# A change to a kernel

A Trainium2 kernel in raw Bass. Each change is traced through the code before it is run; then its result is given, and at the end why.

## The inputs

The reference program's inputs, by name, type and shape:

~~~text
L0_attn_x: float32 [4, 512, 512]
L0_attn_wq: float32 [512, 4096]
L0_attn_wk: float32 [512, 1024]
L0_attn_wv: float32 [512, 1024]
L0_attn_wo: float32 [4096, 512]
L0_ffn_weight: float32 [512, 512]
L0_ffn_scale_param: float32 [512]
L0_c: float32 [4, 512]
L0_wmod: float32 [512, 3072]
L1_attn_Wq: float32 [512, 512]
L1_attn_bq: float32 [512]
L1_attn_Wk: float32 [512, 512]
L1_attn_bk: float32 [512]
L1_attn_Wv: float32 [512, 512]
L1_attn_bv: float32 [512]
L1_attn_Wo: float32 [512, 512]
L1_attn_bo: float32 [512]
L1_ffn_route_w: float32 [8, 512]
L1_ffn_A: float32 [8, 16, 512]
L1_ffn_Bw: float32 [8, 512, 16]
L1_c: float32 [4, 512]
L1_wmod: float32 [512, 3072]
~~~

## The kernel

This version passes the check below. Parts that the changes do not touch are left out, as marked.

~~~python
from contextlib import ExitStack
import numpy as np
import concourse.bass as bass
from concourse import mybir
F32 = mybir.dt.float32
F32R = mybir.dt.float32r
BF16 = mybir.dt.bfloat16
I32 = mybir.dt.int32
ALU = mybir.AluOpType
ACT = mybir.ActivationFunctionType
AX = mybir.AxisListType
P = 128
B, T, D = 4, 512, 512
KT = D // P
HB = 2
NT = HB * T // P
TT = T // P
G, R0, HD = 8, 4, 128
H1, D1 = 32, 16
# ... lines 20 to 42 left out
class Stage:
# ... lines 44 to 47 left out
    def sb(self, name, shape, dt=F32):
        return self.ctx.enter_context(self.nc.sbuf_tensor(f"{self.name}_{name}", shape, dt))
    def ps(self, name, shape):
        return self.ctx.enter_context(self.nc.psum_tensor(f"{self.name}_{name}", shape, F32))
    def sem(self, name):
        s = self.ctx.enter_context(self.nc.semaphore(f"{self.name}_{name}", num=FIRST_SEM + len(self.sems)))
        self.sems.append(s.num)
        return s
# ... lines 56 to 61 left out
def stage_modulation(nc, held, a):
    with Stage(nc, "mod") as st:
# ... lines 64 to 74 left out
        sp = st.sb("sp", [P, KT])
        rs = st.sb("rs", [P, KT])
        pr = [st.ps(f"pr{i}", [B, D]) for i in range(NCH)]
        pc = [st.ps(f"pc{l}", [P, 4, KT, B]) for l in range(2)]
# ... lines 79 to 89 left out
        with nc.Block() as block:
            @block.sync
            def _(sp_):
                for l, c in enumerate((a["c0T"], a["c1T"])):
                    sp_.dma_start(cT[:, :, l * B:(l + 1) * B],
                                  c.rearrange("(k p) b -> p k b", p=P)).then_inc(c_in, 16)
                for l, m in enumerate((a["wmod0"], a["wmod1"])):
# ... lines 97 to 115 left out
            def _(pe):
                pe.wait_ge(silu_done, 1)
                for l in range(2):
                    for k in range(KT):
                        pe.wait_ge(wm_in[l][k], 16)
                        for i in range(NCH):
                            if l and k == 0:
                                pe.wait_ge(row_out, i + 1)
                            mm = pe.matmul(pr[i][:], silu[:, k, l * B:(l + 1) * B], wm[l][:, k, i * D:(i + 1) * D],
                                           start=(k == 0), stop=(k == KT - 1))
                            if k == KT - 1:
                                mm.then_inc(row_full, 1)
                pe.wait_ge(const_in, 16)
                for l in range(2):
                    pe.wait_ge(row_out, (l + 1) * NCH)
                    for ci, c in enumerate(COLS):
                        for m in range(KT):
                            mm = pe.transpose(pc[l][:, ci, m, :], row[:, l, c, m * P:(m + 1) * P], held.ident[0:B, 0:B])
                    mm.then_inc(col_full, 1)
            @block.vector
            def _(dve):
# ... lines 137 to 144 left out
                nc.vector.tensor_reduce(rs[:], w[:], AX.X, ALU.add, apply_absolute_value=True).then_inc(silu_step, 1)
# ... lines 146 to 158 left out
                for l in range(2):
                    dve.wait_ge(col_full, l + 1)
                    for ci in range(4):
                        nc.vector.tensor_scalar(held.modT[:, l, ci, :, :], pc[l][:, ci, :, :],
                                                float(ci % 2), None, ALU.add).then_inc(held_done, 1)
class SignWeights:
    def __init__(self, ctx, nc, a):
        sb = lambda n, s, dt=F32: ctx.enter_context(nc.sbuf_tensor(n, s, dt))
        self.nc, self.a = nc, a
        self.wT, self.sgn, self.rs = sb("sign_raw", [P, KT, D]), sb("sgn", [P, KT, D], F32R), sb("rs", [P, D])
    def sems(self, st):
        self.came, self.signed = st.sem("came"), st.sem("signed")
    def load(self, act):
        act.dma_start(self.wT[:], self.a["w_signT"].rearrange("(k p) n -> p k n", p=P)).then_inc(self.came, 16)
        act.dma_start(self.rs[:], self.a["row_scale"].rearrange("(o d) -> o d", o=1).to_broadcast([P, D])).then_inc(self.came, 16)
    def his(self, act):
        act.wait_ge(self.came, 32)
        for k in range(KT):
            self.nc.scalar.activation(self.sgn[:, k], self.wT[:, k], ACT.Sign).then_inc(self.signed, 1)
    def los(self, pool):
        pass
QKV_ORDER = (1, 0, 2)
class QkvWeights:
# ... lines 182 to 196 stand in the diff
        act.wait_ge(self.b_came, 48)
        for i in QKV_ORDER:
            act.wait_ge(self.came[i], 16)
            for k in range(KT):
                self.nc.scalar.copy(self.wh[:, i, k], self.raw[:, i, k]).then_inc(self.hi, 1)
    def lo_part(self, i, k):
        return self.nc.gpsimd.tensor_tensor(self.wl[:, i, k], self.raw[:, i, k], self.wh[:, i, k].bitcast(F32), ALU.subtract)
    def los(self, pool):
        for k in range(KT):
            pool.wait_ge(self.hi, k + 1)
            self.lo_part(QKV_ORDER[0], k).then_inc(self.lo, 1)
class OutWeights:
    def __init__(self, ctx, nc, a):
        sb = lambda n, s, dt=F32: ctx.enter_context(nc.sbuf_tensor(n, s, dt))
        self.a = a
# ... lines 212 to 220 left out
        sb = lambda n, s, dt=F32: ctx.enter_context(nc.sbuf_tensor(n, s, dt))
# ... lines 222 to 232 left out
class OutGates:
    def __init__(self, ctx, nc, a, half):
        sb = lambda n, s, dt=F32: ctx.enter_context(nc.sbuf_tensor(n, s, dt))
        self.a, self.half = a, half
        self.ga, self.gb = sb("out_ga", [P, HB, D]), sb("out_gb", [P, HB, D])
    def sems(self, st):
        self.came = st.sem("gates_came")
    def load(self, eng):
        for which, gate in ((2, self.ga), (3, self.gb)):
            for b in range(HB):
                eng.dma_start(gate[:, b, :], self.a["gates"][which, bass.ds(self.half * HB + b, 1), :].to_broadcast([P, D])
                              ).then_inc(self.came, 16)
    def landed(self, sp):
        sp.wait_ge(self.came, 16 * 2 * HB)
def load_gates(eng, held, a, which, half, sem):
    for b in range(HB):
        eng.dma_start(held.gate[:, b, :], a["gates"][which, bass.ds(half * HB + b, 1), :].to_broadcast([P, D])).then_inc(sem, 16)
    eng.wait_ge(sem, 16 * HB)
def stage_norm(nc, held, a, layer, which, half, residual=None, weights=None, ahead=None, later=()):
    with Stage(nc, f"ln{layer}{which}") as st:
        x, y, hh, hl = held.x, held.y, held.hh, held.hl
        xn = st.sb("xn", [P, NT, D])
        hf = st.sb("hf", [P, HB * KT, T])
# ... lines 256 to 261 left out
        pT = [st.ps(f"pT{i}", [P, T]) for i in range(HB * KT)]
        x_in = [st.sem(f"x_in{b}") for b in range(HB)]
        gate_in = st.sem("gate_in")
        own_gated, gated, x_new, stat_done, newton = (st.sem(n) for n in ("own_gated", "gated", "x_new", "stat_done", "newton"))
        xn_done, turned, scaled = (st.sem(n) for n in ("xn_done", "turned", "scaled"))
# ... lines 267 to 276 left out
        with nc.Block() as block:
            @block.sync
            def _(sp):
                for b in range(HB):
                    if residual is None:
                        sp.dma_start(x[:, b * TT:(b + 1) * TT, :],
                                     a["x"][bass.ds(half * HB * T + b * T, T), :].rearrange("(j p) d -> p j d", p=P)
# ... lines 284 to 289 left out
            def _(pool):
# ... lines 291 to 294 left out
                if weights:
                    for n, (what, i) in enumerate(FIRST_PARTS):
# ... lines 297 to 300 left out
                for k in range(KT):
                    pool.wait_ge(act_hi, k + 1)
                    nc.gpsimd.tensor_tensor(hl[:, k, 0:T], hf[:, k, :], hh[:, k, 0:T].bitcast(F32), ALU.subtract).then_inc(pool_lo, 1)
                for k in range(2):
                    pool.wait_ge(dve_hi, k + 1)
                    nc.gpsimd.tensor_tensor(hl[:, k, T:2 * T], hf[:, KT + k, :], hh[:, k, T:2 * T].bitcast(F32),
                                            ALU.subtract).then_inc(pool_lo, 1)
            @block.vector
            def _(dve):
# ... lines 310 to 314 left out
                def normalise(b):
                    tiles, s = range(b * TT, (b + 1) * TT), slice(b * TT, (b + 1) * TT)
                    for j in tiles:
                        if residual is None:
                            dve.wait_ge(x_in[b], 16)
                            nc.vector.bn_stats(stats[:, j, :], x[:, j, :]).then_inc(stat_done, 1)
                            continue
# ... lines 322 to 326 left out
                        nc.vector.tensor_tensor(x[:, j, :], x[:, j, :], y[:, j, :], ALU.add).then_inc(x_new, 1)
# ... lines 328 to 334 left out
                    link(nc.vector.tensor_scalar(v, mv[:, s, 1], EPS, None, ALU.add))
                    link(nc.vector.tensor_scalar(t.bitcast(I32), v.bitcast(I32), 1, None, ALU.logical_shift_right))
                    link(nc.vector.tensor_scalar(r.bitcast(I32), t.bitcast(I32), -1.0, float(MAGIC), ALU.mult, ALU.add))
                    for _ in range(NEWTON):
                        link(nc.vector.tensor_tensor(t, r, r, ALU.mult))
                        link(nc.vector.tensor_tensor(t, t, v, ALU.mult))
                        link(nc.vector.tensor_scalar(t, t, -0.5, 1.5, ALU.mult, ALU.add))
# ... lines 342 to 347 left out
                for b in range(HB):
                    normalise(b)
                for k in range(KT):
                    dve.wait_ge(scaled, KT + k + 1)
                    nc.vector.tensor_copy(hh[:, k, T:2 * T], hf[:, KT + k, :]).then_inc(dve_hi, 1)
                for k in range(2, KT):
                    dve.wait_ge(dve_hi, k + 1)
                    nc.vector.tensor_tensor(hl[:, k, T:2 * T], hf[:, KT + k, :], hh[:, k, T:2 * T].bitcast(F32),
                                            ALU.subtract).then_inc(dve_lo, 1)
            @block.tensor
            def _(pe):
                for b in range(HB):
                    for j in range(TT):
                        pe.wait_ge(xn_done, b * TT + j + 1)
                        for k in range(KT):
                            mm = pe.transpose(pT[b * KT + k][:, j * P:(j + 1) * P], xn[:, b * TT + j, k * P:(k + 1) * P],
                                              held.ident)
                    mm.then_inc(turned, 1)
            @block.scalar
            def _(act):
                if weights:
                    act.wait_ge(x_in[HB - 1], 16)
# ... lines 370 to 379 left out
                for b in range(HB):
                    act.wait_ge(turned, b + 1)
                    for k in range(KT):
                        i = b * KT + k
                        nc.scalar.activation(hf[:, i, :], pT[i][:], ACT.Identity,
                                             bias=held.modh[:, layer, ci, k, b:b + 1],
                                             scale=held.modh[:, layer, ci + 1, k, b:b + 1]).then_inc(scaled, 1)
                    if b == 0:
                        for k in range(KT):
                            act.wait_ge(scaled, k + 1)
                            nc.scalar.copy(hh[:, k, 0:T], hf[:, k, :]).then_inc(act_hi, 1)
def stage_half_mod(nc, held, half):
    with Stage(nc, "hm") as st:
        done = st.sem("done")
        with nc.Block() as block:
            @block.vector
            def _(dve):
                nc.vector.tensor_copy(held.modh[:].rearrange("p l c k b -> p (l c k) b"),
                                      held.modT[:].rearrange("p l c k b -> p (l c k) b")[:, :, bass.ds(half * HB, HB)]
                                      ).then_inc(done, 1)
class GroupWeights:
    def __init__(self, ctx, nc, a):
        sb = lambda n, s, dt=F32: ctx.enter_context(nc.sbuf_tensor(n, s, dt))
# ... lines 403 to 408 left out
    def load_qkv(self, eng, sem, g):
        QW = R0 * HD
        eng.dma_start(self.raw_q[:], self.a["wq"][:, bass.ds(g * QW, QW)].rearrange("(k p) n -> p k n", p=P)).then_inc(sem, 16)
        eng.dma_start(self.raw_kv[:], self.a["wkv"][:, :, bass.ds(g * HD, HD)].rearrange("w (k p) n -> p w k n", p=P)).then_inc(sem, 16)
    def load_o(self, eng, sem, g):
        QW = R0 * HD
        eng.dma_start(self.raw_o[:], self.a["wo"][bass.ds(g * QW, QW), :].rearrange("(h p) n -> p h n", p=P)).then_inc(sem, 16)
    def parts(self, what, i):
        if what == "q":
            s = slice(i * HD, (i + 1) * HD)
# ... lines 419 to 422 left out
    def split_hi(self, what, i):
        raw, hi, lo = self.parts(what, i)
        return self.nc.scalar.copy(hi, raw)
    def split_lo(self, what, i):
        raw, hi, lo = self.parts(what, i)
        return self.nc.gpsimd.tensor_tensor(lo, raw, hi.bitcast(F32), ALU.subtract)
FIRST_PARTS = [("kv", 0), ("q", 0), ("kv", 1), ("q", 1), ("q", 2), ("q", 3)]
GB = 8
UNITS = GB * HB
# ... lines 432 to 439 left out
ROPE = [e for e, (kind, _) in enumerate(PROJ) if kind != "V"]
# ... lines 441 to 449 left out
def weight_splits():
    at = [[] for _ in range(NH)]
    for i in range(R0):
        at[i // 2].append(("o", i, 0, None))
    for gr in range(GB):
        n0 = 2 * R0 * gr
        used = lambda kind, i: PROJ.index((kind, i))
        at[n0 + 2].append(("kv", 0, gr + 1, used("K", 2 * gr + 1)))
        at[n0 + 3].append(("kv", 1, gr + 1, used("V", 2 * gr + 1)))
        for i in range(R0):
            at[n0 + 3 + i if i < 3 else n0 + 6].append(("q", i, gr + 1, used("Q", n0 + R0 + i)))
        if gr + 1 < GB:
            for i in range(R0):
                at[n0 + 8 + i].append(("o", i, gr + 1, 4 * (4 * gr + 2 + i // 2) + 3))
# ... lines 464 to 466 left out
def stage_groups(nc, held, a, wts, g):
    QS = HD ** -0.5
    with Stage(nc, "gqa") as st:
        hh, hl, y = held.hh, held.hl, held.y
# ... lines 471 to 478 left out
        full = [st.sb(f"full{i}", [P, T]) for i in range(2)]
# ... lines 480 to 486 left out
        pj = st.ps("pj", [P, T])
        pS = [st.ps(f"pS{i}", [P, T]) for i in range(3)]
        pT = [st.ps(f"pT{i}", [P, T]) for i in range(2)]
        pO, pW = st.ps("pO", [P, T]), st.ps("pW", [P, D])
# ... lines 491 to 507 left out
        def split_no(what, i, group):
            return next(n for n, s in enumerate(SPLIT_LIST) if s[:3] == (what, i, group)) + 1
        def last_split(kinds, group):
            return max(n for n, s in enumerate(SPLIT_LIST) if s[0] in kinds and s[2] == group) + 1
        def step_e(n, slot):
            return [e for e in STEP_PROJ[n] if n and (PROJ[e][0] == "Q") == (slot == 0)]
        with nc.Block() as block:
# ... lines 515 to 525 left out
            def _(pe):
# ... lines 527 to 532 left out
                def project(e):
# ... lines 534 to 538 left out
                    b, group = u % HB, u // HB
                    if group:
                        pe.wait_ge(w_lo, split_no(*(("q", i % R0) if kind == "Q" else ("kv", int(kind == "V"))), group))
                    t = slice(b * T, (b + 1) * T)
                    n = 0
                    for k in range(KT):
                        if kind == "Q":
                            c = slice((i % R0) * HD, (i % R0 + 1) * HD)
                            wh, wl = wts.qh[:, k, c], wts.ql[:, k, c]
                        else:
                            w = int(kind == "V")
                            wh, wl = wts.kvh[:, w, k, :], wts.kvl[:, w, k, :]
                        for wp, hp in ((wh, hh), (wh, hl), (wl, hh)):
                            mm = pe.matmul(bank[e][:], wp, hp[:, k, t], start=(n == 0), stop=(n == 3 * KT - 1))
                            n += 1
                    mm.then_inc(proj_full, 1)
                def turn_values(u):
# ... lines 556 to 558 left out
                    for j in range(TT):
                        mm = pe.transpose(pT[1][:, j * P:(j + 1) * P], vt[:, j * P:(j + 1) * P], held.ident)
                    mm.then_inc(v_turned, 1)
                def scores(n):
# ... lines 563 to 565 left out
                    for s, tiles in enumerate(S_OF):
                        if n:
                            pe.wait_ge(max_done, 4 * (n - 1) + (2, 3, 4)[s])
                        for i in tiles:
                            w, c = (i + 1) * P, S_AT[i][1]
                            t = slice(i * P, (i + 1) * P)
# ... lines 572 to 575 left out
                            mm = pe.matmul(out, ql[r][:, t], kh[u % 2][:, 0:wide], start=False, stop=True)
                        mm.then_inc(s_full, 1)
                def turn(n, jobs):
                    for k, js in jobs:
# ... lines 580 to 585 left out
                        for j in js:
                            for i in range(j, TT):
                                c = PT_OFF[j] - PT_CHUNK[k][0] + (i - j) * P
                                mm = pe.transpose(pT[k % 2][:, c:c + P],
                                                  prob[n % 2][:, P_OFF[i] + j * P:P_OFF[i] + (j + 1) * P], held.ident)
                        mm.then_inc(pt_full, 1)
                def weigh(n):
# ... lines 593 to 600 left out
                    for j in range(TT):
                        pe.wait_ge(pt_lo, 3 * n + PT_OF[j] + 1)
                        w = max((TT - j) * P, NARROW)
                        v = slice(j * P, (j + 1) * P)
                        end = PT_OFF[j] + (TT - j) * P
                        pc = slice(end - w, end)
                        for vp, pp in ((vh, pth), (vh, ptl), (vl, pth)):
                            mm = pe.matmul(pO[:, T - w:], vp[u % 2][:, v], pp[:, pc], start=(m == 0), stop=(m == 11))
                            m += 1
                    mm.then_inc(o_full, 1)
                def out_proj(d):
# ... lines 612 to 614 left out
                    if i == 0:
                        pe.wait_ge(o_lo, 2 * pair + 2)
                        pe.wait_ge(w_lo, split_no("o", (2 * pair + 1) % R0, pair // (R0 * HB // 2)))
                    if d:
                        pe.wait_ge(w_added, d if wbank(d) is wbank(d - 1) else d - 1)
                    t = slice(i * P, (i + 1) * P)
                    m = 0
                    for h in (2 * pair, 2 * pair + 1):
                        for op, wp in ((oh, wts.oh), (oh, wts.ol), (ol, wts.oh)):
                            mm = pe.matmul(wbank(d)[:], op[h % 4][:, t], wp[:, h % R0, :], start=(m == 0), stop=(m == 5))
                            m += 1
                    mm.then_inc(w_full, 1)
# ... lines 627 to 653 left out
            def _(act):
# ... lines 655 to 673 left out
                def exps(n):
                    r = n % 2
                    for s, tiles in enumerate(S_OF):
# ... lines 677 to 679 left out
                        for i in tiles:
                            p = prob[r][:, P_OFF[i]:P_OFF[i] + (i + 1) * P]
                            ins = nc.scalar.activation(p, p, ACT.Exp, scale=-1.0,
                                                       bias=nmax[r][:, i:i + 1], accum_out=den[r][:, i:i + 1])
# ... lines 684 to 724 left out
            def _(dve):
                def leave(e):
# ... lines 727 to 732 left out
                    nc.vector.scalar_tensor_tensor(full[r % 2][:], bank[e][:], scale, held.cosT, ALU.mult,
# ... lines 734 to 737 left out
                def rope_parts(e):
# ... lines 739 to 747 left out
                    dst = kh[i % 2] if kind == "K" else qh[i % 2]
                    nc.vector.tensor_copy(dst[:], full[r % 2][:]).then_inc(rope_hi, 1)
                def maxes(n):
# ... lines 751 to 754 left out
                    for s, tiles in enumerate(S_OF):
                        dve.wait_ge(s_full, 3 * n + s + 1)
                        for i in tiles:
                            w, c = (i + 1) * P, S_AT[i][1]
                            nc.vector.tensor_tensor_reduce(prob[r][:, P_OFF[i]:P_OFF[i] + w], pS[s][:, c:c + w],
                                                           held.mask[:, T - w:T], -1.0, LARGEST, ALU.add, ALU.min,
# ... lines 761 to 775 left out
                def add(d):
# ... lines 777 to 779 left out
                    j = (d // (2 * TT)) % HB * TT + d % TT
                    nc.vector.tensor_tensor(y[:, j, :], wbank(d)[:], y[:, j, :], ALU.add).then_inc(w_added, 1)
# ... lines 782 to 792 left out
                for n in range(NH):
# ... lines 794 to 810 left out
                    if n >= 2:
                        add(2 * (n - 2))
# ... lines 813 to 818 left out
                    if n >= 2:
                        add(2 * (n - 2) + 1)
                for d in range(NTILES - TT, NTILES):
                    add(d)
            @block.gpsimd
            def _(pool):
                def rope(e):
# ... lines 826 to 833 left out
                    nc.gpsimd.tensor_tensor(full[r % 2][:], full[r % 2][:], rot[r % 2][:], ALU.add).then_inc(roped, 1)
                def rope_lo_part(e):
# ... lines 836 to 841 left out
                    nc.gpsimd.tensor_tensor(lo[:], full[r % 2][:], hi[:].bitcast(F32), ALU.subtract).then_inc(rope_lo, 1)
# ... lines 843 to 857 left out
def stage_sign_ffn(nc, held, a, signs, half):
    with Stage(nc, "ffn0") as st:
# ... lines 860 to 864 left out
        ps = [st.ps(f"ps{i}", [P, D]) for i in range(NT)]
        full, scaled, clipped, equal, zeroed, marked, put = (st.sem(n) for n in (
            "full", "scaled", "clipped", "equal", "zeroed", "marked", "put"))
        gate_in = st.sem("gate_in")
        with nc.Block() as block:
# ... lines 870 to 873 left out
            def _(pe):
                for j in range(NT):
                    for k in range(KT):
                        for n, hp in enumerate((held.hh, held.hl)):
                            mm = pe.matmul(ps[j][:], hp[:, k, j * P:(j + 1) * P], sgn[:, k, :],
                                           start=(k == 0 and n == 0), stop=(k == KT - 1 and n == 1))
                    mm.then_inc(full, 1)
            @block.vector
            def _(dve):
# ... lines 883 to 886 left out
                for j in range(NT):
                    dve.wait_ge(full, j + 1)
                    nc.vector.tensor_tensor(z[:, j], ps[j][:], rs[:], ALU.mult).then_inc(scaled, 1)
                    dve.wait_ge(scaled, j + 1)
                    nc.vector.tensor_tensor(same[:, j], z[:, j], z[:, j], ALU.is_equal).then_inc(equal, 1)
                    nc.vector.tensor_scalar(clip[:, j], z[:, j], LIMIT, -LIMIT, ALU.min, ALU.max).then_inc(clipped, 1)
                    nc.vector.tensor_scalar(wild[:, j], z[:, j], 0.0, 0.0, ALU.mult, ALU.not_equal).then_inc(marked, 1)
                    if j >= 2:
                        replace(j - 2)
                replace(NT - 2)
                replace(NT - 1)
            @block.gpsimd
            def _(pool):
                for j in range(NT):
                    pool.wait_ge(clipped, j + 1)
                    pool.wait_ge(equal, j + 1)
                    nc.gpsimd.tensor_tensor(clip[:, j], clip[:, j], same[:, j], ALU.mult).then_inc(zeroed, 1)
LO = 32
# ... lines 905 to 911 stand in the diff
        ps = [st.ps(f"ps{i}", [P, T]) for i in range(8)]
        w_lo, b_scaled, full, left, turned = (st.sem(n) for n in ("w_lo", "b_scaled", "full", "left", "turned"))
        stored = [st.sem(f"stored{i}") for i in range(NB)]
        bo, bg = st.sb("bo", [P, D]), st.sb("bg", [P, HB, D])
        k_zeroed, bo_in, bias_gated, biased = (st.sem(n) for n in ("k_zeroed", "bo_in", "bias_gated", "biased"))
# ... lines 917 to 922 stand in the diff
                sp.dma_start(bo[:], a["b1o"].rearrange("(o d) -> o d", o=1).to_broadcast([P, D])).then_inc(bo_in, 16)
                for n, (w, b, m) in enumerate(items):
# ... lines 925 to 937 stand in the diff
                    if n >= 8:
                        if n - 8 < FIRST_V:
                            pe.wait_ge(left, n - 7)
                        else:
                            pe.wait_ge(turned, n - 7)
# ... lines 943 to 964 stand in the diff
                                         scale=D1 ** -0.5 if w == 0 else 1.0).then_inc(left, 1)
# ... lines 966 to 980 stand in the diff
                    for k in range(KT):
                        ws.lo_part(w, k).then_inc(w_lo, 1)
                nc.gpsimd.memset(kd0[:], 0.0).then_inc(k_zeroed, 1)
                pool.wait_ge(bo_in, 16)
                for b in range(HB):
                    nc.gpsimd.tensor_tensor(bg[:, b], bo[:], gates.ga[:, b], ALU.mult).then_inc(bias_gated, 1)
                for j in range(NT):
                    pool.wait_ge(bias_gated, j // TT + 1)
                    nc.gpsimd.tensor_tensor(held.x[:, j, :], held.x[:, j, :], bg[:, j // TT], ALU.add).then_inc(biased, 1)
VW = D1 + 1
UB = 4
LU = LO // UB
LC = 4
TC = 4 * LC
CU = LU // LC
UNITS1 = UB * HB
ROWS = 4 * D1
CHUNKS = UNITS1 * CU
LAG = 4
BEHIND = 6
FIRST_O = CHUNKS
FIRST_R = CHUNKS + 2
def stage_heads_and_finish(nc, held, a, kd0, out, ws, gates, half):
    with Stage(nc, "tail") as st:
        NR, NS, NO, NK, NV = 4, 2, 3, 4, 3
# ... lines 1006 to 1012 stand in the diff
        top = [st.sb(f"top{i}", [P, TC, 1]) for i in range(NR)]
        rden = [st.sb(f"rden{i}", [P, LC, 4, 1]) for i in range(2)]
        o = [st.sb(f"o{b}", [P, D1, 4, LO]) for b in range(HB)]
        at = st.sb("at", [P, KT, T])
        yg = [st.sb(f"yg{i}", [P, D]) for i in range(2)]
        xn = st.sb("xn", [P, TT, D])
        hf = st.sb("hf", [P, TT, KT, P])
        stats, mv = st.sb("stats", [P, NT, 6]), st.sb("mv", [P, NT, 2])
        var, rstd, step = st.sb("var", [P, NT]), st.sb("rstd", [P, NT]), st.sb("step", [P, NT])
        hs, wt, wtT = st.sb("hs", [P, TT, NA]), st.sb("wt", [P, TT, NE * R1]), st.sb("wtT", [P, T])
        best_v, best = st.sb("best_v", [P, TT, 1]), st.sb("best", [P, TT, 1])
        rank, route = st.sb("rank", [P, TT, NE]), st.sb("route", [P, TT, NE])
        zg = [st.sb(f"zg{i}", [P, D]) for i in range(2)]
        pS = [st.ps(f"pS{i}", [P, TC, H1]) for i in range(NS)]
        pO = [st.ps(f"pO{i}", [P, LC, 4, VW]) for i in range(NO)]
        pG = [st.ps(f"pG{i}", [P, D]) for i in range(8 - NS - NO)]
        qk_in = [st.sem(f"qk_in{u}") for u in range(UNITS1)]
        v_in = [st.sem(f"v_in{u}") for u in range(UNITS1)]
        k_zeroed = st.sem("k_zeroed")
        v_zeroed, ones = [st.sem(f"v_zeroed{i}") for i in range(NV)], [st.sem(f"ones{i}") for i in range(NV)]
        s_full, copied, top_done, shifted, exp_done, masked, turned = (st.sem(n) for n in (
            "s_full", "copied", "top_done", "shifted", "exp_done", "masked", "turned"))
        pv_full, recip, o_left = st.sem("pv_full"), st.sem("recip"), st.sem("o_left")
        at_in = [[st.sem(f"at_in{b}{j}") for j in range(TT)] for b in range(HB)]
# ... lines 1037 to 1040 left out
        w_turned, w_left, z_full, z_gated, added, stored = (st.sem(n) for n in (
            "w_turned", "w_left", "z_full", "z_gated", "added", "stored"))
        NEWTON = 3
        HALF = CHUNKS // HB
# ... lines 1045 to 1063 left out
                pe.wait_ge(w_left, i + 1)
            if was == "u":
                pe.wait_ge(z_gated, i + 1)
        def rows(u):
            return slice(ROWS * (u % 2), ROWS * (u % 2) + ROWS)
        def load_scores(eng, u):
            b, ls, i = u // UB, slice(u % UB * LU, u % UB * LU + LU), u % NK // 2
            eng.dma_start(qq[i][rows(u)], a["qp"][b, :, :, ls, :].rearrange("j d l x -> (j d) l x")).then_inc(qk_in[u], 16)
            if u == 2:
                eng.wait_ge(k_zeroed, 1)
            for j in range(4):
                p0 = ROWS * (u % 2) + D1 * j
                eng.dma_start(kd[i][p0:p0 + D1, j], a["kp"][b, j, :, ls, :].rearrange("d l (r h) -> d (l r) h", h=H1)
                              ).then_inc(qk_in[u], 16)
        def load_values(eng, u):
            b, l0 = u // UB, u % UB * LU
# ... lines 1080 to 1088 stand in the diff
                eng.dma_start(at[32 * q:32 * q + 32, :, j * P:(j + 1) * P], src).then_inc(at_in[b][j], 16)
        with nc.Block() as block:
            @block.sync
            def _(sp):
                for u in range(UNITS1 + 1):
                    if u < UNITS1:
                        if u >= NK:
                            sp.wait_ge(s_full, CU * (u - NK + 1))
                        load_scores(sp, u)
                    if u:
                        if u > NV:
                            sp.wait_ge(pv_full, CU * (u - NV))
                        load_values(sp, u - 1)
                sp.wait_ge(o_left, HALF)
                for j in range(TT):
                    gather(sp, 0, j)
# ... lines 1105 to 1108 left out
                for j in range(NT):
                    sp.wait_ge(added, j + 1)
                    sp.dma_start(a["out"][bass.ds(half * HB * T + j * P, P), :], x[:, j, :]).then_inc(stored, 16)
                sp.wait_ge(stored, 16 * NT)
            @block.tensor
            def _(pe):
                def scores(c):
                    u, l0 = c // CU, c % CU * LC
                    if c % CU == 0:
                        pe.wait_ge(qk_in[u], 80)
                    if c >= NS:
                        pe.wait_ge(copied, c - NS + 1)
                    for l in range(LC):
                        for r in range(4):
                            mm = pe.matmul(pS[c % NS][32 * r:32 * r + 32, 4 * l:4 * l + 4, :],
                                           qq[u % NK // 2][rows(u), l0 + l, r * H1:(r + 1) * H1],
                                           kd[u % NK // 2][rows(u), :, 4 * (l0 + l) + r, :], start=True, stop=True)
                    mm.then_inc(s_full, 1)
                def weigh(c):
                    u, s0 = c // CU, c % CU * TC
                    if c % CU == 0:
                        pe.wait_ge(v_in[u], 64)
                    pe.wait_ge(turned, c + 1)
                    if c >= NO:
                        pe.wait_ge(o_left, c - NO + 1)
# ... lines 1134 to 1140 stand in the diff
                    wait_bank(pe, "o", j)
                    for k in range(KT):
                        mm = pe.matmul(bank("o", j)[:], at[:, k, j % TT * P:(j % TT + 1) * P], out.w[:, k, :],
                                       start=(k == 0), stop=(k == KT - 1))
                    mm.then_inc(p_full, 1)
                def turn(j):
                    pe.wait_ge(xn_done, j + 1)
                    wait_bank(pe, "t", j)
                    for k in range(KT):
                        mm = pe.transpose(bank("t", j)[:, k * P:(k + 1) * P], xn[:, j % TT, k * P:(k + 1) * P], held.ident)
                    mm.then_inc(x_turned, 1)
                def down(j):
                    pe.wait_ge(scaled, KT * (j + 1))
                    wait_bank(pe, "a", j)
                    for k in range(KT):
                        mm = pe.matmul(bank("a", j)[:, 0:NA], hf[:, j % TT, k], ws.wA[:, k, :],
                                       start=(k == 0), stop=(k == KT - 1))
                    mm.then_inc(a_full, 1)
                def turn_weights(b):
                    pe.wait_ge(routed, b + 1)
                    wait_bank(pe, "w", b)
                    for j in range(TT):
                        mm = pe.transpose(bank("w", b)[:, j * P:(j + 1) * P], wt[:, j, :], held.ident)
                    mm.then_inc(w_turned, 1)
                def up(j):
                    pe.wait_ge(w_left, j // TT + 1)
                    wait_bank(pe, "u", j)
                    pe.matmul(bank("u", j)[:], wtT[:, j % TT * P:(j % TT + 1) * P], ws.wB[:], start=True, stop=True).then_inc(z_full, 1)
# ... lines 1169 to 1199 left out
            def _(act):
# ... lines 1201 to 1203 left out
                def feature(j):
# ... lines 1205 to 1208 left out
                    for k in range(KT):
                        nc.scalar.activation(hf[:, j % TT, k], bank("t", j)[:, k * P:(k + 1) * P], ACT.Identity,
                                             bias=held.modh[:, 1, 2, k, b:b + 1], scale=held.modh[:, 1, 3, k, b:b + 1]).then_inc(scaled, 1)
# ... lines 1212 to 1230 left out
                zeros = held.mask[:, 0:P].rearrange("p (o x) -> p o x", o=1).to_broadcast([P, 4 * LU, P])
                nc.scalar.copy(kd[1][:].rearrange("p j (s r) g -> p (j s) (r g)", r=4), zeros).then_inc(k_zeroed, 1)
# ... lines 1233 to 1249 left out
            def _(dve):
# ... lines 1251 to 1269 left out
                def transpose(c):
                    dve.wait_ge(masked, c + 1)
                    if c >= NR:
                        dve.wait_ge(pv_full, c - NR + 1)
                    nc.vector.transpose(pt[c % NR][:].rearrange("p t h -> p (t h)"),
                                        prob[c % NR][:].rearrange("p t h -> p (t h)")).then_inc(turned, 1)
                def output(c):
                    b, l0 = c // HALF, c % HALF * LC
                    dve.wait_ge(pv_full, c + 1)
                    nc.vector.reciprocal(rden[c % 2][:], pO[c % NO][:, :, :, D1:]).then_inc(recip, 1)
                    dve.wait_ge(recip, c + 1)
                    nc.vector.tensor_tensor(o[b][:, :, :, l0:l0 + LC].rearrange("p x j l -> p l j x"), pO[c % NO][:, :, :, 0:D1],
                                            rden[c % 2][:].to_broadcast([P, LC, 4, D1]), ALU.mult).then_inc(o_left, 1)
                def residual(j):
# ... lines 1284 to 1286 left out
                    nc.vector.tensor_tensor(x[:, j, :], x[:, j, :], yg[j % 2][:], ALU.add).then_inc(x_new, 1)
                    dve.wait_ge(x_new, j + 1)
                    nc.vector.bn_stats(stats[:, j, :], x[:, j, :]).then_inc(stat_done, 1)
                def normalise(b):
                    tiles, s = range(b * TT, (b + 1) * TT), slice(b * TT, (b + 1) * TT)
# ... lines 1292 to 1296 left out
                    link(nc.vector.tensor_scalar(v, mv[:, s, 1], EPS, None, ALU.add))
                    link(nc.vector.tensor_scalar(t.bitcast(I32), v.bitcast(I32), 1, None, ALU.logical_shift_right))
                    link(nc.vector.tensor_scalar(r.bitcast(I32), t.bitcast(I32), -1.0, float(MAGIC), ALU.mult, ALU.add))
                    for _ in range(NEWTON):
                        link(nc.vector.tensor_tensor(t, r, r, ALU.mult))
                        link(nc.vector.tensor_tensor(t, t, v, ALU.mult))
                        link(nc.vector.tensor_scalar(t, t, -0.5, 1.5, ALU.mult, ALU.add))
# ... lines 1304 to 1309 left out
                def choose(b):
# ... lines 1311 to 1316 left out
                    chosen(nc.vector.tensor_tensor(rank[:], logits, best_v[:].to_broadcast(wide), ALU.is_ge))
                    for j in range(TT):
                        ins = nc.vector.tensor_tensor(route[:, j, :], rank[:, j, :], held.ranks, ALU.mult)
                    chosen(ins)
                    chosen(nc.vector.tensor_reduce(best[:], route[:], AX.X, ALU.max))
                    chosen(nc.vector.tensor_tensor(rank[:], route[:], best[:].to_broadcast(wide), ALU.is_equal))
                    chosen(nc.vector.tensor_tensor(route[:], rank[:], best_v[:].to_broadcast(wide), ALU.mult))
                    for j in range(TT):
                        ins = nc.vector.tensor_tensor(wt[:, j, :].rearrange("p (e r) -> p e r", e=NE),
                                                      hs[:, j, 0:NE * R1].rearrange("p (e r) -> p e r", e=NE),
                                                      route[:, j, :].rearrange("p (e o) -> p e o", o=1).to_broadcast([P, NE, R1]), ALU.mult)
                    ins.then_inc(routed, 1)
                def gated(j):
                    dve.wait_ge(z_full, j + 1)
                    if j >= 2:
                        dve.wait_ge(added, j - 1)
                    nc.vector.tensor_tensor(zg[j % 2][:], bank("u", j)[:], gb[:, j // TT], ALU.mult).then_inc(z_gated, 1)
# ... lines 1334 to 1340 stand in the diff
                    if c < CHUNKS:
                        tops(c)
                    if 2 <= c < CHUNKS + 2:
                        threshold(c - 2)
                        transpose(c - 2)
                    if FIRST_R <= c < FIRST_R + TT:
                        residual(c - FIRST_R)
                normalise(0)
                choose(0)
                residual(4)
                residual(5)
                gated(0)
                residual(6)
                gated(1)
                residual(7)
                normalise(1)
                gated(2)
                gated(3)
                choose(1)
                for j in range(TT, NT):
                    gated(j)
            @block.gpsimd
            def _(pool):
                for i in range(1, NV):
# ... lines 1365 to 1371 stand in the diff
                    if c >= NR:
                        pool.wait_ge(turned, c - NR + 1)
                    nc.gpsimd.tensor_tensor(prob[c % NR][:], sc[c % NR][:], top[c % NR][:].to_broadcast([P, TC, H1]),
                                            ALU.subtract).then_inc(shifted, 1)
                for j in range(NT):
                    pool.wait_ge(z_gated, j + 1)
                    nc.gpsimd.tensor_tensor(x[:, j, :], x[:, j, :], zg[j % 2][:], ALU.add).then_inc(added, 1)
def build(nc, a):
    with ExitStack() as ctx:
        sb = lambda n, s, dt=F32: ctx.enter_context(nc.sbuf_tensor(n, s, dt))
        held = Held()
        W = 3 * T + P + NE
        held.consts = sb("consts", [P, W])
        held.cosT, held.sinT = held.consts[:, 0:T], held.consts[:, T:2 * T]
        held.ident = held.consts[:, 2 * T:2 * T + P]
# ... lines 1387 to 1389 left out
        held.modh = sb("modh", [P, 2, 4, KT, HB])
# ... lines 1391 to 1393 left out
        held.gate = sb("gate", [P, HB, D])
        kd0 = held.y[:].rearrange("p (j h) (s g) -> p j (h s) g", j=4, g=H1)
        def features(fctx, name):
            fsb = lambda n, s, dt=F32: fctx.enter_context(nc.sbuf_tensor(f"{name}_{n}", s, dt))
            held.hh, held.hl = fsb("hh", [P, KT, HB * T], F32R), fsb("hl", [P, KT, HB * T], F32R)
        with nc.Fori(0, B // HB) as half:
# ... lines 1400 to 1415 left out
                with ExitStack() as qctx:
                    features(qctx, "second")
                    qkv = QkvWeights(qctx, nc, a)
                    stage_norm(nc, held, a, 1, 0, half, residual=1, ahead=qkv, later=(gates, out, lora))
                    stage_qkv(nc, held, a, qkv, kd0, gates)
                stage_heads_and_finish(nc, held, a, kd0, out, lora, gates, half)
def kernel(**inputs):
    import numpy as _np
    import concourse.bacc as _bacc
    from concourse import mybir as _mybir
    from concourse.bass_utils import run_bass_kernel_spmd as _run
    i = {k: _np.asarray(v) for k, v in inputs.items()}
    wq = i["L0_attn_wq"]
    dim_head = _np.arange(D).reshape(H1, D1).T.reshape(-1)
    arrays = {
        "x": i["L0_attn_x"].reshape(B * T, D), "wq": wq, "wkv": _np.stack([i["L0_attn_wk"], i["L0_attn_wv"]]),
# ... lines 1432 to 1441 stand in the diff
    arrays = {f"in_{k}": _np.ascontiguousarray(v) for k, v in arrays.items()}
    nc = _bacc.Bacc("TRN2", target_bir_lowering=False, num_devices=1)
    a = {k[3:]: nc.dram_tensor(k, v.shape, _mybir.dt.from_np(v.dtype), kind="ExternalInput").ap() for k, v in arrays.items()}
# ... lines 1445 to 1451 stand in the diff
    return r.results[0]["out"].reshape(B, T, D)
~~~

## The check

Each version is built for the chip and then run in the instruction-level simulator with its race detector on. The run must end, and the outputs must be finite and agree with the reference within bounds. A version can fail by a data race, a semaphore race, a deadlock, NaN or inf, wrong values, a read of memory that it has not written, or a refusal by the build. The simulator fills memory that was never written with NaN and refuses most reads of bytes that still belong to an earlier tile.

## Change 1, to the kernel above

~~~diff
--- before.py
+++ after.py
@@ -182,15 +182,14 @@
     def __init__(self, ctx, nc, a):
         sb = lambda n, s, dt=F32: ctx.enter_context(nc.sbuf_tensor(n, s, dt))
         self.nc, self.a = nc, a
-        self.raw, self.bias, self.vbias = sb("qkv_raw", [P, 3, KT, D]), sb("qkv_bias", [P, 2, KT]), sb("qkv_vbias", [P, D])
+        self.raw, self.bias = sb("qkv_raw", [P, 3, KT, D]), sb("qkv_bias", [P, 3, KT])
         self.wh, self.wl = sb("qkv_wh", [P, 3, KT, D], F32R), sb("qkv_wl", [P, 3, KT, D], F32R)
     def sems(self, st):
         self.b_came, self.hi, self.lo = st.sem("b_came"), st.sem("ahead_hi"), st.sem("ahead_lo")
         self.came = [st.sem(f"came{i}") for i in range(3)]
     def load(self, act):
-        for i in range(2):
-            act.dma_start(self.bias[:, i], self.a[("b1q", "b1k")[i]]).then_inc(self.b_came, 16)
-        act.dma_start(self.vbias[:], self.a["b1v"].rearrange("(o d) -> o d", o=1).to_broadcast([P, D])).then_inc(self.b_came, 16)
+        for i in range(3):
+            act.dma_start(self.bias[:, i], self.a[("b1q", "b1k", "b1v")[i]]).then_inc(self.b_came, 16)
         for i in QKV_ORDER:
             act.dma_start(self.raw[:, i], self.a[("w1q", "w1k", "w1v")[i]].rearrange("(k p) n -> p k n", p=P)).then_inc(self.came[i], 16)
     def his(self, act):
@@ -905,7 +904,7 @@
 def stage_qkv(nc, held, a, ws, kd0, gates):
     with Stage(nc, "qkv") as st:
         hh, hl = held.hh, held.hl
-        wh, wl, bias, vbias = ws.wh, ws.wl, ws.bias, ws.vbias
+        wh, wl, bias = ws.wh, ws.wl, ws.bias
         NB = 4
         flat = [st.sb(f"flat{i}", [P, T]) for i in range(NB)]
         rest = [st.sb(f"rest{i}", [P, T]) for i in range(NB)]
@@ -917,6 +916,10 @@
         items = [(w, b, m) for w in QKV_ORDER for b in range(HB) for m in range(KT)]
         N = len(items)
         FIRST_V = 2 * HB * KT
+        total, stored_by = [0] * NB, []
+        for n, (w, b, m) in enumerate(items):
+            total[n % NB] += 64 if w == 2 else 16
+            stored_by.append(total[n % NB])
         with nc.Block() as block:
             @block.sync
             def _(sp):
@@ -925,13 +928,14 @@
                     sp.wait_ge(turned, n + 1)
                     src = rest[n % NB]
                     if w == 2:
-                        dst = a["vp"][b].rearrange("(t r) x -> r t x", r=KT)[m]
-                        sp.dma_start(dst, src[:]).then_inc(stored[n % NB], 16)
+                        for d in range(4):
+                            sp.dma_start(a["vp"][b, :, :, 4 * m + d].rearrange("r g x -> g r x"),
+                                         src[32 * d:32 * d + 32].rearrange("p (r x) -> p r x", r=4)).then_inc(stored[n % NB], 16)
                     else:
                         dst = a["kp" if w == 1 else "qp"][b, :, 4 * m:4 * m + 4].rearrange("j d l x -> (d l) j x")
                         sp.dma_start(dst, src[:].rearrange("p (j x) -> p j x", j=4)).then_inc(stored[n % NB], 16)
                 for i in range(NB):
-                    sp.wait_ge(stored[i], 16 * (N // NB))
+                    sp.wait_ge(stored[i], total[i])
             @block.tensor
             def _(pe):
                 for n, (w, b, m) in enumerate(items):
@@ -943,22 +947,22 @@
                     for k in range(KT):
                         if b == 0 and m == 0 and n:
                             pe.wait_ge(w_lo, (QKV_ORDER.index(w) - 1) * KT + k + 1)
-                        if w == 2:
-                            t = slice(b * T + m * P, b * T + (m + 1) * P)
-                            for i, (hp, wp) in enumerate(((hh, wh), (hl, wh), (hh, wl))):
-                                mm = pe.matmul(ps[n % 8][:], hp[:, k, t], wp[:, w, k, :],
-                                               start=(k == 0 and i == 0), stop=(k == KT - 1 and i == 2))
-                        else:
-                            c = slice(m * P, (m + 1) * P)
-                            for i, (wp, hp) in enumerate(((wh, hh), (wh, hl), (wl, hh))):
-                                mm = pe.matmul(ps[n % 8][:], wp[:, w, k, c], hp[:, k, b * T:(b + 1) * T],
-                                               start=(k == 0 and i == 0), stop=(k == KT - 1 and i == 2))
+                        c = slice(m * P, (m + 1) * P)
+                        for i, (wp, hp) in enumerate(((wh, hh), (wh, hl), (wl, hh))):
+                            mm = pe.matmul(ps[n % 8][:], wp[:, w, k, c], hp[:, k, b * T:(b + 1) * T],
+                                           start=(k == 0 and i == 0), stop=(k == KT - 1 and i == 2))
                     mm.then_inc(full, 1)
             @block.scalar
             def _(act):
                 act.wait_ge(b_scaled, 1)
-                for n, (w, b, m) in enumerate(items[:FIRST_V]):
+                for n, (w, b, m) in enumerate(items):
                     act.wait_ge(full, n + 1)
+                    if w == 2:
+                        act.wait_ge(stored[n % NB], stored_by[n - NB])
+                        nc.scalar.activation(rest[n % NB][:].rearrange("p (r l j) -> p j r l", r=4, j=4),
+                                             ps[n % 8][:].rearrange("p (j r l) -> p j r l", j=4, r=4), ACT.Identity,
+                                             bias=bias[:, w, m:m + 1]).then_inc(turned, 1)
+                        continue
                     if n >= NB:
                         act.wait_ge(turned, n - NB + 1)
                     nc.scalar.activation(flat[n % NB][:], ps[n % 8][:], ACT.Identity, bias=bias[:, w, m:m + 1],
@@ -966,15 +970,11 @@
             @block.vector
             def _(dve):
                 nc.vector.tensor_scalar(bias[:, 0], bias[:, 0], D1 ** -0.5, None, ALU.mult).then_inc(b_scaled, 1)
-                for n in range(N):
+                for n in range(FIRST_V):
                     if n >= NB:
-                        dve.wait_ge(stored[n % NB], 16 * (n // NB))
-                    if n < FIRST_V:
-                        dve.wait_ge(left, n + 1)
-                        nc.vector.transpose(rest[n % NB][:], flat[n % NB][:]).then_inc(turned, 1)
-                    else:
-                        dve.wait_ge(full, n + 1)
-                        nc.vector.tensor_tensor(rest[n % NB][:], ps[n % 8][:], vbias[:], ALU.add).then_inc(turned, 1)
+                        dve.wait_ge(stored[n % NB], stored_by[n - NB])
+                    dve.wait_ge(left, n + 1)
+                    nc.vector.transpose(rest[n % NB][:], flat[n % NB][:]).then_inc(turned, 1)
             @block.gpsimd
             def _(pool):
                 for w in QKV_ORDER[1:]:
@@ -1006,7 +1006,7 @@
         x, ga, gb, NA = held.x, gates.ga, gates.gb, ws.NA
         kd = [kd0, st.sb("kd1", [P, 4, 4 * LU, H1])]
         qq = [st.sb(f"qq{i}", [P, LU, P]) for i in range(NK // 2)]
-        bd = [st.sb(f"bd{i}", [P, 4, 4 * LU, VW]) for i in range(NV)]
+        bd = [st.sb(f"bd{i}", [P, 4, VW, 4 * LU]) for i in range(NV)]
         sc = [st.sb(f"sc{i}", [P, TC, H1]) for i in range(NR)]
         prob = [st.sb(f"prob{i}", [P, TC, H1]) for i in range(NR)]
         pt = [st.sb(f"pt{i}", [P, TC, H1]) for i in range(NR)]
@@ -1080,9 +1080,7 @@
             if u < NV:
                 eng.wait_ge(ones[u], 4)
             for r in range(4):
-                t0 = (LO * r + l0) * KT
-                src = a["vp"][b, t0:t0 + KT * LU, :].rearrange("t (g x) -> g t x", g=H1)
-                eng.dma_start(bd[u % NV][32 * r:32 * r + 32, r, :, 0:D1], src).then_inc(v_in[u], 16)
+                eng.dma_start(bd[u % NV][32 * r:32 * r + 32, r, 0:D1], a["vp"][b, r, :, :, 4 * l0:4 * l0 + 4 * LU]).then_inc(v_in[u], 16)
         def gather(eng, b, j):
             for q in range(4):
                 src = o[b][32 * j:32 * j + 32].rearrange("p (k q) r l -> p q k (r l)", q=4)[:, q]
@@ -1134,7 +1132,7 @@
                     for l in range(LC):
                         for j in range(4):
                             mm = pe.matmul(pO[c % NO][32 * j:32 * j + 32, l], pt[c % NR][:, 4 * l + j, :],
-                                           bd[u % NV][:, :, s0 + 4 * l + j, :], start=True, stop=True)
+                                           bd[u % NV][:, :, :, s0 + 4 * l + j], start=True, stop=True)
                     mm.then_inc(pv_full, 1)
                 def project(j):
                     pe.wait_ge(at_in[j // TT][j % TT], 64)
@@ -1334,7 +1332,7 @@
                 nc.vector.memset(bd[0][:], 0.0).then_inc(v_zeroed[0], 1)
                 dve.wait_ge(v_zeroed[0], 1)
                 for r in range(4):
-                    nc.vector.memset(bd[0][32 * r:32 * r + 32, r, :, D1:], 1.0).then_inc(ones[0], 1)
+                    nc.vector.memset(bd[0][32 * r:32 * r + 32, r, D1], 1.0).then_inc(ones[0], 1)
                 for c in range(CHUNKS + BEHIND):
                     if c >= BEHIND:
                         output(c - BEHIND)
@@ -1365,7 +1363,7 @@
                     nc.gpsimd.memset(bd[i][:], 0.0).then_inc(v_zeroed[i], 1)
                     pool.wait_ge(v_zeroed[i], 1)
                     for r in range(4):
-                        nc.gpsimd.memset(bd[i][32 * r:32 * r + 32, r, :, D1:], 1.0).then_inc(ones[i], 1)
+                        nc.gpsimd.memset(bd[i][32 * r:32 * r + 32, r, D1], 1.0).then_inc(ones[i], 1)
                         pool.wait_ge(ones[i], r + 1)
                 for c in range(CHUNKS):
                     pool.wait_ge(top_done, c + 1)
@@ -1432,10 +1430,10 @@
         "wo": i["L0_attn_wo"], "w_sign": i["L0_ffn_weight"], "w_signT": i["L0_ffn_weight"].T,
         "scale_param": i["L0_ffn_scale_param"].reshape(KT, P).T, "c0T": i["L0_c"].T, "c1T": i["L1_c"].T,
         "wmod0": i["L0_wmod"], "wmod1": i["L1_wmod"],
-        "w1q": i["L1_attn_Wq"][dim_head].T, "w1k": i["L1_attn_Wk"][dim_head].T, "w1v": i["L1_attn_Wv"].T,
+        "w1q": i["L1_attn_Wq"][dim_head].T, "w1k": i["L1_attn_Wk"][dim_head].T, "w1v": i["L1_attn_Wv"][dim_head].T,
         "w1o": i["L1_attn_Wo"].T[dim_head],
         "b1q": i["L1_attn_bq"][dim_head].reshape(KT, P).T, "b1k": i["L1_attn_bk"][dim_head].reshape(KT, P).T,
-        "b1v": i["L1_attn_bv"], "b1o": i["L1_attn_bo"],
+        "b1v": i["L1_attn_bv"][dim_head].reshape(KT, P).T, "b1o": i["L1_attn_bo"],
         "routeT": i["L1_ffn_route_w"].T, "loraAT": i["L1_ffn_A"].reshape(NE * R1, D).T,
         "loraBT": i["L1_ffn_Bw"].transpose(0, 2, 1).reshape(NE * R1, D), "tables": tables(),
     }
@@ -1445,7 +1443,7 @@
     a["out"] = nc.dram_tensor("out", (B * T, D), F32, kind="ExternalOutput").ap()
     a["gates"] = nc.dram_tensor("gates", (4, B, D), F32).ap()
     a["row_scale"] = nc.dram_tensor("row_scale", (D,), F32).ap()
-    for n, shape in (("qp", (HB, 4, D1, LO, P)), ("kp", (HB, 4, D1, LO, P)), ("vp", (HB, T, D))):
+    for n, shape in (("qp", (HB, 4, D1, LO, P)), ("kp", (HB, 4, D1, LO, P)), ("vp", (HB, 4, H1, D1, P))):
         a[n] = nc.dram_tensor(n, shape, F32).ap()
     build(nc, a)
     r = _run(nc, [arrays], core_ids=[0])
~~~

### Trace

1. The hunks, in diff order.
   - `QkvWeights`: `vbias` [P, D] goes. `bias` grows from [P, 2, KT] to [P, 3, KT], and three bias loads still increment `b_came`.
   - `stage_qkv` names: `vbias` is dropped. New Python lists `total` and `stored_by` appear.
   - Sync queue: a V item now makes four DMAs into `vp`, 64 on `stored[n % NB]`. The final waits use `total[i]`.
   - PE: V uses the Q/K form, weights stationary, 512 tokens moving.
   - ACT: it runs all 24 items. V items write `rest[n % NB]` from `ps[n % 8]` and increment `turned`.
   - DVE: only items 0 to 15 remain, still incrementing `turned`.
   - Tail: `bd` becomes [P, 4, VW, 4 * LU]. The value load, the moving operand in `weigh` and both `ones` memsets follow.
   - Host: `w1v` and `b1v` are permuted by `dim_head`. `vp` becomes (HB, 4, H1, D1, P).

2. Bias. `load` issues three DMAs of [128, 4] into `bias[:, i]`, 16 each, and `act.wait_ge(self.b_came, 48)` still asks for all three. ACT is the engine that later reads `bias[:, 2, m:m + 1]`, after that wait on its own queue and across a stage. DVE scales only `bias[:, 0]`, so V's bias is not altered. Space shrinks by 2048 - 16 bytes per partition. This closes.

3. Does the V layout agree end to end? `dim_head` puts h*16+d at position d*32+h. Chunk m therefore holds d = 4m to 4m+3, with partition 32*dd + h.
   - ACT reads token t = 128j + 32r + l as (j, r, l) and writes it at 128r + 4l + j of `rest`. Both views are [128, 4, 4, 32], a partition dim and three free dims.
   - The store for dd takes partitions 32dd to 32dd+31 as [32, 4, 128] to `vp[b, r, g, 4m+dd, x]` with g = h and x = 4l + j. The destination view "g r x" is [32, 4, 128] with contiguous runs of 128.
   - The load `vp[b, r, :, :, 4*l0:4*l0+32]` is [32, 16, 32]. Its target `bd[...][32r:32r+32, r, 0:16]` is [32, 16, 32], with index s = 4(l-l0) + j.
   - Formerly row (32r+l)*4 + j held token 128j+32r+l, giving the same s. The values agree.

4. `weigh`: `bd[..][:, :, :, s0 + 4 * l + j]` is [128, 4, 17] with element steps 544 and 32. s0 is 0 or 16, so the largest index is 16+12+3 = 31, inside 32. The output `pO[..][32j:32j+32, l]` is [32, 4, 17] as before. The steps stay inside one partition and every address is a multiple of 4 bytes, so the operand is legal. The ones land in `bd[..][32r:32r+32, r, 16]`, 32 elements, and column 16 supplies the denominator. The other blocks remain zero from the full memset, and `eng.wait_ge(ones[u], 4)` precedes the first load. This closes.

5. PE. Item 16 (w=2, b=0, m=0) uses `wp[:, 2, k, 0:128]` and `hp[:, k, 0:512]`: 12 matmuls into one 2 KiB bank, the first with `start`. Item 23 writes `ps[7]`. For every n from 8 to 23, n-8 is at most 15, which is below 16, so the wait is `left` >= n-7, at most 16, and ACT supplies exactly 16. The `turned` branch is dead. Banks used by items 16 to 23 are not rewritten in this stage. No bank conflict follows.

6. `stored` counts. Each slot has four Q/K items (16, 32, 48, 64), then two V items (128, 192).
   - DVE at n=4 waits for `stored_by[0]` = 16, and at n=15 for 48.
   - ACT at n=16 waits for `stored[0]` >= 64, at n=20 for 128, and at n=23 for `stored[3]` >= 128.
   - The last waits ask 192.
   - At each of these waits, no later store on that slot can have been issued if the store queue took items in true order. The totals themselves are reachable, so no deadlock comes from the counts.

7. Does `turned` still count items in order? The sync queue runs `sp.wait_ge(turned, n + 1)` and takes value n+1 to mean that item n is in `rest`. DVE makes increments for items 0 to 15. ACT makes those for 16 to 23. The question is whether ACT's increment for item 16 is ordered after DVE's for item 15.
   - Before item 16, ACT waits for `full` >= 17 and `stored[0]` >= 64.
   - `full` = 17 comes from PE. At n=16 PE waited for `left` >= 9, plus weight splits, neither of which follows DVE's items 13 to 15.
   - `stored[0]` = 64 means the store of item 12 landed. That store followed `turned` >= 13, so it covers DVE items 0 to 12 only.
   - ACT's earlier waits on `turned` end at n=15 with `act.wait_ge(turned, 12)`.
   - Nothing covers DVE items 13, 14 and 15.

8. An interleaving from step 7. DVE has finished items 0 to 12, so `turned` = 13, and item 12 has been stored. DVE stands at item 13 in the transpose itself. ACT has already produced `left` through 16 and finishes item 16: `turned` goes to 14. `sp.wait_ge(turned, 14)` for item 13 now passes, and the store reads `rest[1]` before DVE wrote item 13 there. The wait that DVE's fourteenth increment should meet has been met by ACT's first.

9. Can pacing remove it? PE must do 12 matmuls of 512 columns between `full` 16 and `full` 17, so in a typical run DVE may be done with item 15 first. That is time, not a semaphore edge. The former code had one producer of `turned`, DVE for all 24 items, whose queue is in order; the new code has two engines that are unordered at the hand-over. The waits at n=13, 14 and 15 are each open to ACT's increments for items 16, 17 and 18.

10. The remaining hand-over in memory: ACT writes `rest[0]` for item 16 after `stored[0]` >= 64, which covers the store that read item 12 and so the transpose that wrote it. By itself that slot is ordered. `flat` is still guarded for items 4 to 15 by `turned`, where only DVE can yet have incremented. Later V increments, items 16 to 23, all come from ACT in its queue order. Stage exit waits for all `stored` totals before the tail loads `vp`.

11. Weighing. Layout, shapes, space, PSUM reuse and the `stored` totals close. The one fault is `turned` with increments from DVE and ACT and no edge from DVE's items 13 to 15 to ACT's item 16. Early data in `rest` would be its consequence, but the ambiguous wait comes first and does not need a bad schedule to exist. The forecast is a semaphore race on `turned`; the doubt is whether the detector flags it when the timing happens to be benign.

Verdict before the run: it fails with a semaphore race (chance of passing: 14 in 100).

### Result

The version failed with a semaphore race.

~~~text
SemaphoreRace: Activation (I-12422) increments semaphore 164:qkv_turned from 16 to 17 and is not ordered after SP (I-12010)'s wait for it >= 14, which can be met by DVE (I-12484) (incremented it to 14) and also by this update: on hardware the wait may pass after either.
~~~

## Trying a fix

Step 7 found it: ACT's item 16 takes `turned` (semaphore 164) from 16 to 17 with no edge after DVE's items 13 to 15, so SP's wait for 14 is ambiguous. ACT must wait for DVE's sixteenth increment before its first V item; one wait covers all three open waits.

~~~diff
--- before.py
+++ after.py
@@ -959,4 +959,6 @@
                     act.wait_ge(full, n + 1)
                     if w == 2:
+                        if n == FIRST_V:
+                            act.wait_ge(turned, FIRST_V)
                         act.wait_ge(stored[n % NB], stored_by[n - NB])
                         nc.scalar.activation(rest[n % NB][:].rearrange("p (r l j) -> p j r l", r=4, j=4),
~~~

Only DVE can bring `turned` to 16, so every ACT increment now follows all sixteen that SP's earlier waits count. DVE's item 15 needs `left` 16, already issued by ACT, and item 11's store, so no cycle forms. No count or space changes. The remaining risk is a fault hidden behind the race, in the strided V layout or the tail; the trace's index arithmetic there closes, so passing is likely. Chance of passing: 88 in 100.

The patched version passed the check.

The pass confirms that one wait on ACT orders its increments after DVE's sixteen; the patched version was not run on a chip. The patch cures the fault and keeps the whole change. It gives up one overlap: ACT's item 16 can no longer run while DVE still has items 13 to 15 to finish. PE's `turned` branch stays unreachable, harmless.

## Why change 1 failed

By the rule for counting waits, an increment that a wait did not count, but that could meet it in place of one that it counted, must follow either the wait or the increments that it counted; ACT's followed neither. Before the change, DVE's in-order queue made every increment of `turned`, so each value named one item.

By the Trainium skill's architecture overview, the engines run in parallel and synchronize only through semaphores, so a chip could store the old `rest[1]` into `qp` (not run).

The trace in hindsight. Step 7 decided it: `stored[0]` >= 64 covers DVE's items 0 to 12 only.

Step 9 is false in one phrase: "are each open to ACT's increments for items 16, 17 and 18". ACT's item 17 waits for `stored[1]` >= 64, a store that follows SP's wait for 14, and item 18 waits likewise for `stored[2]` >= 64, which follows the wait for 15. So the wait for 14 is open only to item 16, that for 15 to items 16 and 17, that for 16 to all three. The fix's "all three open waits" also counts too few: the wait for 17 is open to items 17 and 18, and that for 18 to item 18, because item 17 does not follow DVE's items 14 and 15, nor item 18 DVE's item 15. The added wait orders all of these.

The result settles the doubt of step 11: the checker objected although DVE's increments came first. The pass of the patched version agrees with the V layout of steps 3 and 4. Step 2 rested in part on left-out lines: the calls of `load` and `his` in `stage_norm` are not printed. The deciding step 7 did not.

To carry over. When part of a loop moves to another engine but keeps incrementing the same counting semaphore, look for an edge to the new engine's first increment from the old engine's last increments, or from the waits that count them; without either, add a wait that makes one, or give the new engine its own semaphore.
